# Score units of the attention stage: the row-maximum matmuls and their 0/1 stationary operands, recut from 32 to 64 partitions

A Trainium2 kernel in Tile, reviewed for correctness before it was run.

## The reference

~~~python
import numpy as np
import jax
import jax.numpy as jnp
def _softmax(x, axis=-1):
    return jax.nn.softmax(x, axis=axis)
def _gelu(x):
    return jax.nn.gelu(x, approximate=True)
def _silu(x):
    return jax.nn.silu(x)
def _sigmoid(x):
    return jax.nn.sigmoid(x)
def _layernorm(x, axis=-1, eps=1e-05):
    m = jnp.mean(x, axis=axis, keepdims=True)
    v = jnp.var(x, axis=axis, keepdims=True)
    return (x - m) / jnp.sqrt(v + eps)
def _scatter_add(tgt, idx, src, axis=0):
    return tgt.at[idx].add(src)
def _segment_sum(src, seg, n):
    return jax.ops.segment_sum(src, seg, n)
kernel_name = 'mk_sandwich_d1_jaxref_r4_7a4c79'
def setup_inputs(seed: int=0):
    np.random.seed(seed)
    _w = jnp.asarray
    def _L0_attn_setup():
        import jax, jax.numpy as jnp
        import numpy as np
        B, N, D = (8, 256, 256)
        H = 16
        HD = D // H
        key = jax.random.key(seed)
        ks = jax.random.split(key, 5)
        s = 0.02
        return {'x': jax.random.normal(ks[0], (B, N, D), dtype=jnp.float32), 'w_attn': jax.random.normal(ks[1], (D, 3 * D), dtype=jnp.float32) * s, 'b_attn': jnp.zeros((3 * D,), dtype=jnp.float32), 'w_proj': jax.random.normal(ks[2], (D, D), dtype=jnp.float32) * s, 'b_proj': jnp.zeros((D,), dtype=jnp.float32)}
    _L0_attn_in = _L0_attn_setup()
    def _L0_ffn_setup():
        import jax, jax.numpy as jnp
        import numpy as np
        D_IN, D_HID = (256, 1024)
        def _ternary(key, shape):
            return jax.random.randint(key, shape, -1, 2).astype(jnp.float32)
        def _tlin(x, w, s):
            return jnp.einsum('bsi,oi->bso', x, w) * s
        key = jax.random.key(seed)
        ks = jax.random.split(key, 12)
        inv = lambda fan: 1.0 / np.sqrt(fan).astype(np.float32)
        return {'x': jax.random.normal(ks[0], (4, 512, D_IN), dtype=jnp.float32), 'w1_w': _ternary(ks[1], (D_HID, D_IN)), 'w1_s': jax.random.uniform(ks[2], (D_HID,), dtype=jnp.float32) * inv(D_IN), 'w2_w': _ternary(ks[3], (D_HID, D_IN)), 'w2_s': jax.random.uniform(ks[4], (D_HID,), dtype=jnp.float32) * inv(D_IN), 'h1_w': _ternary(ks[5], (D_HID, D_HID)), 'h1_s': jax.random.uniform(ks[6], (D_HID,), dtype=jnp.float32) * inv(D_HID), 'h2_w': _ternary(ks[7], (D_HID, D_HID)), 'h2_s': jax.random.uniform(ks[8], (D_HID,), dtype=jnp.float32) * inv(D_HID), 'w3_w': _ternary(ks[9], (D_IN, D_HID)), 'w3_s': jax.random.uniform(ks[10], (D_IN,), dtype=jnp.float32) * inv(D_HID)}
    _L0_ffn_in = _L0_ffn_setup()
    _d = {'L0_attn_x': _L0_attn_in['x'], 'L0_attn_w_attn': _L0_attn_in['w_attn'], 'L0_attn_b_attn': _L0_attn_in['b_attn'], 'L0_attn_w_proj': _L0_attn_in['w_proj'], 'L0_attn_b_proj': _L0_attn_in['b_proj'], 'L0_ffn_w1_w': _L0_ffn_in['w1_w'], 'L0_ffn_w1_s': _L0_ffn_in['w1_s'], 'L0_ffn_w2_w': _L0_ffn_in['w2_w'], 'L0_ffn_w2_s': _L0_ffn_in['w2_s'], 'L0_ffn_h1_w': _L0_ffn_in['h1_w'], 'L0_ffn_h1_s': _L0_ffn_in['h1_s'], 'L0_ffn_h2_w': _L0_ffn_in['h2_w'], 'L0_ffn_h2_s': _L0_ffn_in['h2_s'], 'L0_ffn_w3_w': _L0_ffn_in['w3_w'], 'L0_ffn_w3_s': _L0_ffn_in['w3_s']}
    _x0 = _d['L0_attn_x']
    _d['L0_attn_x'] = jax.random.normal(jax.random.fold_in(jax.random.key(seed), 1), (1, 4096, 256), dtype=_x0.dtype)
    del _x0
    return _d
def reference(L0_attn_x, L0_attn_w_attn, L0_attn_b_attn, L0_attn_w_proj, L0_attn_b_proj, L0_ffn_w1_w, L0_ffn_w1_s, L0_ffn_w2_w, L0_ffn_w2_s, L0_ffn_h1_w, L0_ffn_h1_s, L0_ffn_h2_w, L0_ffn_h2_s, L0_ffn_w3_w, L0_ffn_w3_s):
    def _L0_attn_ref(x, w_attn, b_attn, w_proj, b_proj):
        import jax, jax.numpy as jnp
        import numpy as np
        B, N, D = (8, 256, 256)
        H = 16
        HD = D // H
        b, n, d = x.shape
        hd = d // H
        scale = hd ** (-0.5)
        qkv = x @ w_attn + b_attn
        q, k, v = jnp.split(qkv, 3, axis=-1)
        q = q.reshape(b, n, H, hd).transpose(0, 2, 1, 3)
        k = k.reshape(b, n, H, hd).transpose(0, 2, 1, 3)
        v = v.reshape(b, n, H, hd).transpose(0, 2, 1, 3)
        logits = jnp.einsum('bhqd,bhkd->bhqk', q, k) * scale
        causal = jnp.tril(jnp.ones((n, n), dtype=bool))
        logits = jnp.where(causal[None, None, :, :], logits, -jnp.inf)
        weights = jax.nn.softmax(logits, axis=-1)
        out = jnp.einsum('bhqk,bhkd->bhqd', weights, v)
        out = out.transpose(0, 2, 1, 3).reshape(b, n, d)
        return out @ w_proj + b_proj
    def _L0_ffn_ref(x, w1_w, w1_s, w2_w, w2_s, h1_w, h1_s, h2_w, h2_s, w3_w, w3_s):
        import jax, jax.numpy as jnp
        import numpy as np
        D_IN, D_HID = (256, 1024)
        def _ternary(key, shape):
            return jax.random.randint(key, shape, -1, 2).astype(jnp.float32)
        def _tlin(x, w, s):
            return jnp.einsum('bsi,oi->bso', x, w) * s
        h = jax.nn.silu(_tlin(x, w1_w, w1_s)) * _tlin(x, w2_w, w2_s)
        h = jax.nn.gelu(_tlin(h, h1_w, h1_s), approximate=False)
        h = jax.nn.gelu(_tlin(h, h2_w, h2_s), approximate=False)
        return _tlin(h, w3_w, w3_s)
    x = L0_attn_x
    x = x + _layernorm(_L0_attn_ref(_layernorm(x, axis=-1), L0_attn_w_attn, L0_attn_b_attn, L0_attn_w_proj, L0_attn_b_proj), axis=-1)
    x = x + _layernorm(_L0_ffn_ref(_layernorm(x, axis=-1), L0_ffn_w1_w, L0_ffn_w1_s, L0_ffn_w2_w, L0_ffn_w2_s, L0_ffn_h1_w, L0_ffn_h1_s, L0_ffn_h2_w, L0_ffn_h2_s, L0_ffn_w3_w, L0_ffn_w3_s), axis=-1)
    return x
_drawn_inputs = setup_inputs
def setup_inputs(seed=0):
    import zlib
    import numpy as np
    out = dict(_drawn_inputs(seed))
    spreads = {'L0_attn_b_attn': (0.0, 0.1), 'L0_attn_b_proj': (0.0, 0.1)}
    factors = {}
    for name, (base, spread) in spreads.items():
        noise = np.random.default_rng([zlib.crc32(name.encode()), seed]).standard_normal(out[name].shape)
        drawn = base * np.exp(spread * noise) if base else spread * noise
        out[name] = jnp.asarray(drawn.astype(out[name].dtype))
    for name, factor in factors.items():
        out[name] = (out[name] * factor).astype(out[name].dtype)
    return out
~~~

## The kernel before

This version passed the check below.

~~~python
from collections import deque
from contextlib import ExitStack
from itertools import cycle
import concourse.bass as bass
import concourse.tile as tile
from concourse import mybir
from concourse._compat import with_exitstack
from concourse.masks import make_identity
F32 = mybir.dt.float32
F32R = mybir.dt.float32r
AF = mybir.ActivationFunctionType
ALU = mybir.AluOpType
AX = mybir.AxisListType
PSUM = bass.MemoryType.PSUM
P = 128
QB = 512
NT = QB // P
NEG = -1.0e30
EPS = 1e-5
LAG = 2
LEAD = 3
class Background:
    BESIDE = "beside"
    def __init__(self, beside=lambda: None):
        self.work = deque()
        self.beside = beside
    def piece(self, gen):
        done = next(gen, False)
        while done == self.BESIDE:
            self.beside()
            done = next(gen, False)
        return done
    def add(self, name, gen, size, first=False):
        self.work.insert(0 if first else len(self.work), [name, gen, size])
    def step(self):
        while self.work:
            head = self.work[0]
            head[2] = max(head[2] - 1, 0)
            if self.piece(head[1]) is not False:
                return
            self.work.popleft()
    def pace(self, left):
        for _ in range(-(-sum(size for *_, size in self.work) // left)):
            self.step()
    def finish(self, name=None):
        while self.work and (name is None or any(w[0] == name for w in self.work)):
            self.step()
@with_exitstack
def sandwich_kernel(
    ctx: ExitStack,
    tc: tile.TileContext,
    x: bass.AP,
    w_attn: bass.AP,
    b_attn: bass.AP,
    w_proj: bass.AP,
    b_proj: bass.AP,
    w1: bass.AP,
    w1_s: bass.AP,
    w2: bass.AP,
    w2_s: bass.AP,
    h1: bass.AP,
    h1_s: bass.AP,
    h2: bass.AP,
    h2_s: bass.AP,
    w3: bass.AP,
    w3_s: bass.AP,
    out: bass.AP,
):
    nc = tc.nc
    S, D = x.shape
    F = w1.shape[1]
    H = 16
    HD = D // H
    HW = 32
    VW = HD + 1
    G = H // 4
    NB = S // QB
    DC = D // P
    FC = F // P
    SCALE = HD ** -0.5
    const = ctx.enter_context(tc.tile_pool(name="const", bufs=1))
    xpool = ctx.enter_context(tc.tile_pool(name="xpool", bufs=3))
    scratch = ctx.enter_context(
        tc.tile_pool(name="scratch", bufs=1, space=bass.MemoryType.DRAM)
    )
    stat = ctx.enter_context(tc.tile_pool(name="stat", bufs=3))
    def rows(src, j):
        return src[j * QB : (j + 1) * QB, :].rearrange("(t p) d -> p t d", p=P)
    def load_block(j, src=x):
        t = xpool.tile([P, NT, D], F32, tag="x", name=f"x{j}")
        nc.sync.dma_start(out=t, in_=rows(src, j))
        return t
    x1 = [
        scratch.tile([QB, D], F32, tag=f"x1_{j}", name=f"x1_{j}") for j in range(NB)
    ]
    xb = {j: load_block(j) for j in range(2)}
    flag = ctx.enter_context(tc.tile_pool(name="flag", bufs=1)).tile(
        [1, 1], mybir.dt.int32, tag="flag", name="flag"
    )
    sources = {"w1": w1, "w2": w2, "h1": h1, "h2": h2, "w3": w3}
    rounded = {
        key: scratch.tile(list(src.shape), F32, tag=f"r_{key}", name=f"r_{key}")
        for key, src in sources.items()
    }
    ident = const.tile([P, P], F32, tag="ident", name="ident")
    make_identity(nc, ident)
    neghalf = const.tile([P, NT], F32, tag="neghalf", name="neghalf")
    nc.gpsimd.memset(neghalf, -0.5)
    def layernorm_stats(src, mv, t):
        st = stat.tile([P, nc.vector.BN_STATS_DIM], F32, tag="bn", name="bn")
        nc.vector.bn_stats(st, src)
        nc.vector.bn_aggr(mv[:, t, :], st)
    def layernorm_rstd(mv):
        ve = stat.tile([P, NT], F32, tag="ve", name="ve")
        nc.vector.tensor_scalar_add(ve, mv[:, :, 1], EPS)
        rstd = stat.tile([P, NT], F32, tag="rstd", name="rstd")
        nc.gpsimd.tensor_tensor(rstd, ve, neghalf, ALU.pow)
        return rstd
    def normalize(dst, src, mv, rstd, t, engine=nc.vector):
        engine.tensor_scalar(
            dst, src, mv[:, t, 0:1], rstd[:, t : t + 1], ALU.subtract, ALU.mult
        )
    pieces = ctx.enter_context(tc.tile_pool(name="pieces", bufs=1))
    def piece(tag, name, dtype=F32):
        return pieces.tile([P, QB], dtype, tag=tag, name=name)
    def weight_pieces(key, tags):
        return {
            (c, o): piece(tag, f"{key}_{c}_{o}", F32R) for (c, o), tag in tags.items()
        }
    spare = [f"{t}{i}" for t in ("wqk", "full", "hi", "lo") for i in range(2)]
    TAGS = {key: {(c, o): spare.pop(0) for c in range(DC) for o in range(2)} for key in ("w1", "w2")}
    for key, at in (("h1", 0), ("h2", FC)):
        TAGS[key] = {(c, o): f"k{at + c}_{o}" for o in range(2) for c in range(FC)}
    def load_pieces(src, tiles):
        for (c, o), t in tiles.items():
            nc.sync.dma_start(
                out=t.bitcast(F32), in_=src[c * P : (c + 1) * P, o * QB : (o + 1) * QB]
            )
    wp = const.tile([P, DC, D], F32, tag="wp", name="wp")
    bp = const.tile([P, D], F32, tag="bp", name="bp")
    weighed = [scratch.tile([G, P, QB], F32, tag=f"av_{j}", name=f"avd_{j}") for j in range(NB)]
    inverse = [scratch.tile([H, QB], F32, tag=f"inv_{j}", name=f"invd_{j}") for j in range(NB)]
    PREP, PROJECT, NORM = 22, 20, 12
    def project(j, room):
        xj = load_block(j)
        sums = stat.tile([P, H * QB // P], F32, tag="sums", name=f"sums_{j}")
        heads = weighed[j].rearrange("g (h e) n -> (g h) e n", e=HW)
        nc.sync.dma_start(out=sums, in_=heads[:, HD, :].rearrange("h (a n) -> h a n", a=8))
        for _ in range(3):
            yield True
        nc.vector.reciprocal(sums, sums)
        yield True
        nc.sync.dma_start(out=inverse[j].rearrange("h (a n) -> (h a) n", a=8), in_=sums)
        oT, inv = room.features(j)
        for c in range(DC):
            mine = slice(8 * c, 8 * (c + 1))
            nc.sync.dma_start(out=oT[:, c, :], in_=heads[mine, 0:HD, :])
            nc.sync.dma_start(
                out=inv[:, c, :],
                in_=inverse[j][mine, None, :].to_broadcast([8, HD, QB]),
            )
        for _ in range(4):
            yield True
        for c in range(DC):
            nc.gpsimd.tensor_tensor(oT[:, c, :], oT[:, c, :], inv[:, c, :], ALU.mult)
            yield True
        for _ in range(2):
            yield True
        y = room.tokens(j)
        mv = stat.tile([P, NT, 2], F32, tag="mv", name=f"mvy_{j}")
        for half in range(0, NT, 2):
            ps = room.bank(f"py_{j}_{half}").rearrange("p (t f) -> p t f", t=2)
            for t in range(2):
                for c in range(DC):
                    nc.tensor.matmul(
                        ps[:, t, :],
                        lhsT=oT[:, c, (half + t) * P : (half + t + 1) * P],
                        rhs=wp[:, c, :],
                        start=(c == 0),
                        stop=(c == DC - 1),
                    )
                yield Background.BESIDE
            nc.vector.tensor_tensor(
                y[:, half : half + 2, :],
                ps,
                bp[:, None, :].to_broadcast([P, 2, D]),
                ALU.add,
            )
            for t in range(2):
                layernorm_stats(y[:, half + t, :], mv, half + t)
            yield True
        rstd = layernorm_rstd(mv)
        for t in range(NT):
            normalize(y[:, t, :], y[:, t, :], mv, rstd, t, nc.gpsimd)
            nc.gpsimd.tensor_tensor(y[:, t, :], y[:, t, :], xj[:, t, :], ALU.add)
            yield True
        nc.sync.dma_start(out=rows(x1[j], 0), in_=y)
        yield True
    def norm_block(j, room, done):
        xj = xb[j] = load_block(0, x1[j])
        for _ in range(3):
            yield True
        mv = stat.tile([P, NT, 2], F32, tag="mv", name=f"mvf_{j}")
        for t in range(NT):
            layernorm_stats(xj[:, t, :], mv, t)
            yield True
        rstd = layernorm_rstd(mv)
        xh = room.tokens(j)
        for t in range(NT):
            normalize(xh[:, t, :], xj[:, t, :], mv, rstd, t)
        yield True
        pts = [room.bank(f"ptf_{j}_{c}") for c in range(DC)]
        for c in range(DC):
            for t in range(NT):
                nc.tensor.transpose(
                    pts[c][:, t * P : (t + 1) * P], xh[:, t, c * P : (c + 1) * P], ident
                )
        done(pts)
        yield True
    ALL_ENGINES = {
        mybir.EngineType.PE,
        mybir.EngineType.Pool,
        mybir.EngineType.DVE,
        mybir.EngineType.Activation,
        mybir.EngineType.SP,
    }
    xT0 = const.tile([P, DC, QB], F32, tag="xT0", name="xT0")
    with ExitStack() as actx:
        aw = actx.enter_context(tc.tile_pool(name="aw", bufs=1))
        kv = actx.enter_context(tc.tile_pool(name="kv", bufs=1))
        wk2 = actx.enter_context(tc.tile_pool(name="wk2", bufs=2))
        wk1 = actx.enter_context(tc.tile_pool(name="wk1", bufs=1))
        qp = actx.enter_context(tc.tile_pool(name="qp", bufs=3))
        ep = actx.enter_context(tc.tile_pool(name="ep", bufs=5))
        ps_s = actx.enter_context(tc.tile_pool(name="ps_s", bufs=2, space=PSUM))
        ps_av = actx.enter_context(tc.tile_pool(name="ps_av", bufs=1, space=PSUM))
        ps_m = actx.enter_context(tc.tile_pool(name="ps_m", bufs=3, space=PSUM))
        def bank(name):
            return ps_m.tile([P, 512], F32, tag="m", name=name)
        def two_banks(name):
            return ps_s.tile([P, 2, QB], F32, tag="s", name=name)
        class Room:
            def bank(self, name):
                return two_banks(name)[:, 0, :]
            def features(self, j):
                return [wk1.tile([P, DC, QB], F32, tag=t, name=f"{t}_{j}") for t in ("o", "inv")]
            def tokens(self, j):
                return wk1.tile([P, NT, D], F32, tag="y", name=f"y_{j}")
        wqk = [piece(f"wqk{d}", f"wqk{d}") for d in range(DC)]
        for d in range(DC):
            nc.scalar.dma_start(out=wqk[d], in_=w_attn[d * P : (d + 1) * P, 0 : 2 * D])
        wv = aw.tile([P, DC, D], F32, tag="wv", name="wv")
        nc.scalar.dma_start(
            out=wv, in_=w_attn[:, 2 * D : 3 * D].rearrange("(c p) f -> p c f", p=P)
        )
        bv = aw.tile([P, DC], F32, tag="bv", name="bv")
        nc.scalar.dma_start(out=bv, in_=b_attn[2 * D : 3 * D].rearrange("(c p) -> p c", p=P))
        bqk = aw.tile([P, 2 * DC], F32, tag="bqk", name="bqk")
        nc.scalar.dma_start(out=bqk, in_=b_attn[0 : 2 * D].rearrange("(s p) -> p s", p=P))
        nc.vector.tensor_scalar(bqk[:, 0:DC], bqk[:, 0:DC], SCALE, None, ALU.mult)
        two = aw.tile([P, 1], F32, tag="two", name="two")
        nc.vector.tensor_reduce(
            two,
            ident.rearrange("p (h e) -> p h e", e=HW)[:, :, 0:2],
            AX.XY,
            ALU.add,
        )
        identr = aw.tile([P, P], F32R, tag="identr", name="identr")
        nc.vector.tensor_copy(identr, ident)
        ones = aw.tile([P, P], F32R, tag="ones", name="ones")
        nc.vector.tensor_copy(ones, two.to_broadcast([P, P]))
        nc.scalar.dma_start(out=wp, in_=w_proj.rearrange("(c p) f -> p c f", p=P))
        nc.scalar.dma_start(out=bp, in_=b_proj.partition_broadcast(P))
        mask = aw.tile([P, QB], F32, tag="mask", name="mask")
        nc.gpsimd.memset(mask, 0.0)
        nc.gpsimd.affine_select(
            out=mask[:, QB - P : QB],
            in_=mask[:, QB - P : QB],
            compare_op=ALU.is_ge,
            fill=NEG,
            base=0,
            pattern=[[-1, P]],
            channel_multiplier=1,
        )
        vb, qT, mT = [], {}, {}
        halves_of = {
            (s, j): scratch.tile([H, 2, 2, HD, QB], F32, tag=f"{s}_{j}", name=f"{s}_{j}")
            for s in "kq"
            for j in range(NB)
        }
        def features(j, s, c, engine):
            i = "qk".index(s)
            ps = two_banks(f"p{s}_{j}_{c}")[:, 0, :]
            for d in range(DC):
                nc.tensor.matmul(
                    ps,
                    lhsT=wqk[d][:, i * D + c * P : i * D + (c + 1) * P],
                    rhs=xTs[j][:, d, :],
                    start=(d == 0),
                    stop=(d == DC - 1),
                )
                yield Background.BESIDE
            full = piece(f"full{c % 2}", f"full{s}_{j}_{c}")
            nc.scalar.activation(
                full,
                ps,
                AF.Identity,
                bias=bqk[:, i * DC + c : i * DC + c + 1],
                scale=1.0 if i else SCALE,
            )
            hi = piece(f"hi{c % 2}", f"hi{s}_{j}_{c}")
            engine.tensor_copy(hi.bitcast(F32R), full)
            lo = piece(f"lo{c % 2}", f"lo{s}_{j}_{c}")
            engine.tensor_tensor(lo.bitcast(F32R), full, hi.bitcast(F32R), ALU.subtract)
            for half, part in enumerate((hi, lo)):
                for d in range(2):
                    at = (d, half) if i else (half, d)
                    nc.sync.dma_start(
                        out=halves_of[s, j][8 * c : 8 * (c + 1), at[0], at[1]], in_=part
                    )
        def load_rows(tag, name, key, j, h):
            t = (piece if key == "k" else query)(tag, name, F32R)
            nc.sync.dma_start(
                out=t.bitcast(F32),
                in_=halves_of[key, j][h : h + 2].rearrange("h a b d n -> (h a b d) n"),
            )
            return t
        def query(tag, name, dtype):
            return qp.tile([P, QB], dtype, tag=tag, name=name)
        def queries(j, g):
            qT[j, g] = [
                load_rows(f"q{pr}", f"q{pr}_{j}_{g}", "q", j, 4 * g + 2 * pr) for pr in range(2)
            ]
        chunks = [(n, c) for n in range(G * NB) for c in range(n // G + 1)]
        RING = 2 * NB
        kT, asked = {}, [0]
        def keys(n, c):
            for pr in range(2):
                kT[n, c, pr] = load_rows(
                    f"k{asked[0] % RING}_{pr}", f"k{n}_{c}_{pr}", "k", c, 4 * (n % G) + 2 * pr
                )
            asked[0] += 1
        def ask(n, kt):
            while asked[0] < len(chunks) and chunks[asked[0]][0] <= n + 2:
                if asked[0] >= RING and chunks[asked[0] - RING] >= (n, (kt - 1) // NT):
                    return
                keys(*chunks[asked[0]])
        xTs = {}
        def prep(j, engine=nc.gpsimd):
            xj = xb[j] if j in xb else load_block(j)
            for _ in range(3):
                yield True
            mv = stat.tile([P, NT, 2], F32, tag="mv", name=f"mv_{j}")
            for t in range(NT):
                layernorm_stats(xj[:, t, :], mv, t)
                yield True
            v_j = kv.tile([P, NT, H * VW + HD], F32, tag=f"v{j}", name=f"v{j}")
            vb.append(v_j)
            nc.gpsimd.memset(v_j[:, :, H * VW :], 0.0)
            v_heads = v_j[:, :, 0 : H * VW].rearrange("p t (h e) -> p t h e", e=VW)
            nc.gpsimd.memset(v_heads[:, :, :, HD:VW], 1.0)
            rstd = layernorm_rstd(mv)
            for t in range(NT):
                normalize(xj[:, t, :], xj[:, t, :], mv, rstd, t, engine)
                yield True
            for _ in range(3):
                yield True
            xT = xTs[j] = wk1.tile([P, DC, QB], F32, tag="T", name=f"xT_{j}")
            ps = two_banks(f"pt_{j}")
            for c in range(DC):
                for t in range(NT):
                    nc.tensor.transpose(
                        ps[:, c, t * P : (t + 1) * P], xj[:, t, c * P : (c + 1) * P], ident
                    )
            nc.scalar.copy(xT, ps)
            yield True
            for s in "kq":
                for c in range(DC):
                    yield from features(j, s, c, engine)
                    yield True
            for half in range(0, NT, 2):
                ps = two_banks(f"pv_{j}_{half}")[:, 0, :].rearrange("p (t f) -> p t f", t=2)
                for t in range(2):
                    for c in range(DC):
                        nc.tensor.matmul(
                            ps[:, t, :],
                            lhsT=xT[:, c, (half + t) * P : (half + t + 1) * P],
                            rhs=wv[:, c, :],
                            start=(c == 0),
                            stop=(c == DC - 1),
                        )
                    yield Background.BESIDE
                nc.scalar.copy(
                    v_heads[:, half : half + 2, :, 0:HD],
                    ps.rearrange("p t (h d) -> p t h d", d=HD),
                )
                yield True
        def maxima(j, g):
            mcol = mcols[g % 2]
            neg = stat.tile([P, NT, 4], F32, tag="neg", name=f"neg_{j}_{g}")
            for t in range(NT):
                mx = stat.tile([P, 4, NB], F32, tag="mx", name=f"mx_{j}_{g}_{t}")
                for c in range(j + 1):
                    n = QB if c < j else (t + 1) * P
                    yield [(j, g, t, c, pr, n, mx, neg, mcol) for pr in (1, 0)]
        class MaxUnit:
            def __init__(self, j, g, t, c, pr, n, mx, neg, mcol):
                self.at = j, g, t, c, pr
                self.n, self.mx, self.neg, self.mcol = n, mx, neg, mcol
                self.ps = {h: bank(f"pm_{j}_{g}_{t}_{c}_{h}") for h in (2 * pr, 2 * pr + 1)}
                self.diagonal = c == j
            def products(self):
                j, g, t, c, pr = self.at
                n = self.n
                for i, ps in enumerate(self.ps.values()):
                    r = slice(i * P // 2, (i + 1) * P // 2)
                    nc.tensor.matmul(
                        ps[:, 0:n],
                        lhsT=qT[j, g][pr][r, t * P : (t + 1) * P],
                        rhs=kT[G * j + g, c, pr][r, 0:n],
                        start=True,
                        stop=True,
                    )
            def finish(self):
                j, g, t, c, pr = self.at
                n = self.n
                for h, ps in self.ps.items():
                    if not self.diagonal:
                        nc.vector.tensor_reduce(
                            self.mx[:, h, c : c + 1], ps[:, 0:n], AX.X, ALU.max
                        )
                        continue
                    nc.vector.tensor_tensor_reduce(
                        out=ps[:, 0:n],
                        in0=ps[:, 0:n],
                        in1=mask[:, QB - n : QB],
                        scale=1.0,
                        scalar=-3.0e38,
                        op0=ALU.add,
                        op1=ALU.max,
                        accum_out=self.mx[:, h, c : c + 1],
                    )
                if not (self.diagonal and pr == 0):
                    return False
                neg, mcol = self.neg, self.mcol
                nc.vector.tensor_reduce(
                    neg[:, t, :], self.mx[:, :, 0 : j + 1], AX.X, ALU.max, negate=True
                )
                if t < NT - 1:
                    return False
                high = stat.tile([P, NT, 4], F32R, tag="high", name=f"high_{j}_{g}")
                nc.vector.tensor_copy(high, neg)
                col = mcol.rearrange("p t (i pr e) -> p t pr i e", i=2, pr=2)
                by_pair = [a.rearrange("p t (pr i) -> p t pr i", pr=2) for a in (neg, high)]
                nc.vector.tensor_copy(col[:, :, :, :, 0], by_pair[1])
                nc.vector.tensor_tensor(col[:, :, :, :, 1], *by_pair, ALU.subtract)
                return True
            def to_rows(self):
                j, g = self.at[:2]
                ps = two_banks(f"pmt_{j}_{g}")[:, 0, :]
                for t in range(NT):
                    nc.tensor.matmul(
                        ps[:, t * P : (t + 1) * P],
                        lhsT=self.mcol[:, t, :],
                        rhs=identr,
                        start=True,
                        stop=True,
                    )
                mrow = wk2.tile([P, QB], F32R, tag="mrow", name=f"mrow_{j}_{g}")
                nc.vector.tensor_copy(mrow, ps)
                mT[j, g] = mrow
        class ScoreUnit:
            def __init__(self, j, g, kt, pr, alone=False):
                self.at = j, g, kt, pr
                c, tt = divmod(kt, NT)
                self.k = kT[G * j + g, c, pr][:, tt * P : (tt + 1) * P]
                self.diagonal = c == j
                self.q0 = tt * P if self.diagonal else 0
                name = f"s_{j}_{g}_{kt}_{pr}"
                if alone:
                    self.ps = [bank(f"{name}_{i}") for i in range(2)]
                else:
                    both = ps_s.tile([P, 2, QB], F32, tag="s", name=name)
                    self.ps = [both[:, i, :] for i in range(2)]
                self.sources = [p[:, None, :] for p in self.ps] if alone else [both]
            def products(self):
                j, g, kt, pr = self.at
                for i in range(2):
                    r = slice(i * P // 2, (i + 1) * P // 2)
                    nc.tensor.matmul(
                        self.ps[i][:, self.q0 :],
                        lhsT=self.k[r, :],
                        rhs=qT[j, g][pr][r, self.q0 :],
                        start=True,
                        stop=False,
                    )
                for i in range(2):
                    r = slice((2 * i + pr) * HW, (2 * i + pr + 1) * HW)
                    nc.tensor.matmul(
                        self.ps[i][:, self.q0 :],
                        lhsT=ones[r, :],
                        rhs=mT[j, g][r, self.q0 :],
                        start=False,
                        stop=True,
                    )
            def finish(self):
                j, g, kt, pr = self.at
                q0 = self.q0
                e = ep.tile([P, 2, QB], F32, tag="e", name=f"e_{j}_{g}_{kt}_{pr}")
                at = 0
                for ps in self.sources:
                    n = ps.shape[1]
                    nc.scalar.activation(e[:, at : at + n, q0:], ps[:, :, q0:], AF.Exp)
                    at += n
                if self.diagonal:
                    at = e[:, :, q0 : q0 + P]
                    nc.gpsimd.affine_select(
                        out=at,
                        in_=at,
                        compare_op=ALU.is_ge,
                        fill=0.0,
                        base=0,
                        pattern=[[0, 2], [1, P]],
                        channel_multiplier=-1,
                    )
                return e
        class Values:
            def __init__(self):
                self.queue = deque()
                self.av = None
            def add(self, j, g, kt, q0, es, now):
                self.queue.append((now + LAG, j, g, kt, q0, es))
            def step(self, now):
                if not self.queue or self.queue[0][0] > now:
                    return
                _, j, g, kt, q0, es = self.queue.popleft()
                last = NT * (j + 1) - 1
                if self.av is None:
                    self.av = ps_av.tile([P, QB], F32, tag="av", name=f"av_{j}_{g}")
                for h in range(4):
                    o = (4 * g + h) * VW
                    nc.tensor.matmul(
                        self.av[h * HW : (h + 1) * HW, q0:],
                        lhsT=vb[kt // NT][:, kt % NT, o : o + HW],
                        rhs=es[h // 2][:, h % 2, q0:],
                        start=(kt == 0),
                        stop=(kt == last),
                    )
                if kt == last:
                    av_sb = wk1.tile([P, QB], F32, tag="av_sb", name=f"av_sb_{j}_{g}")
                    nc.scalar.copy(av_sb, self.av)
                    self.av = None
                    nc.sync.dma_start(out=weighed[j][g], in_=av_sb)
                    if g == G - 1 and j < NB - 1:
                        bg.add(("project", j), project(j, room), PROJECT)
        mcols = [aw.tile([P, NT, P], F32R, tag=f"mcol{i}", name=f"mcol{i}") for i in range(2)]
        for mcol in mcols:
            nc.gpsimd.memset(mcol.bitcast(F32), 0.0)
        PW = 256
        fit = aw.tile([P, PW], F32, tag="fit", name="fit")
        nc.gpsimd.memset(fit, 1.0)
        def halve_weights():
            places = [
                (key, (slice(c * P, (c + 1) * P), slice(o, o + PW)))
                for key, src in sources.items()
                for c in range(src.shape[0] // P)
                for o in range(0, src.shape[1], PW)
            ]
            loaded, done = deque(), deque()
            def load(key, at):
                w = wk2.tile([P, PW], F32, tag="wc", name="wc")
                nc.sync.dma_start(out=w, in_=sources[key][at])
                loaded.append(w)
            def store():
                key, at, hi = done.popleft()
                nc.sync.dma_start(out=rounded[key][at], in_=hi.bitcast(F32))
            load(*places[0])
            yield True
            for n, (key, at) in enumerate(places):
                if done:
                    store()
                if n + 1 < len(places):
                    load(*places[n + 1])
                w = loaded.popleft()
                hi = wk2.tile([P, PW], F32R, tag="wh", name="wh")
                nc.gpsimd.tensor_copy(hi, w)
                nc.gpsimd.tensor_tensor(w, w, hi, ALU.subtract)
                nc.gpsimd.tensor_scalar(w, w, 0.0, None, ALU.is_equal)
                nc.gpsimd.tensor_tensor(fit, fit, w, ALU.mult)
                done.append((key, at, hi))
                yield True
            store()
        def count_low():
            col = stat.tile([P, 1], F32, tag="col", name="col")
            nc.vector.tensor_reduce(col, fit, AX.X, ALU.add)
            ps = two_banks("pcol")[:, 0, :]
            nc.tensor.transpose(ps[0:1, 0:P], col, ident)
            total = stat.tile([1, 1], F32, tag="total", name="total")
            nc.vector.tensor_reduce(total, ps[0:1, 0:P], AX.X, ALU.add)
            nc.vector.tensor_scalar(flag, total, float(P * PW), None, ALU.is_lt)
        bg = Background(lambda: unit_beside())
        halving = halve_weights()
        actx.enter_context(tc.manual_schedule(engines=ALL_ENGINES))
        room = Room()
        def first_features(pts):
            for c in range(DC):
                nc.scalar.copy(xT0[:, c, :], pts[c])
        items = [(j, g) for j in range(NB) for g in range(G)]
        count = [NT * (j + 1) for j, g in items]
        first = [sum(count[:n]) for n in range(len(items) + 1)]
        stream = (pair for item in items for pair in maxima(*item))
        rows_due = deque()
        def issue(unit):
            unit.products()
            done = unit.finish()
            if done is True:
                rows_due.append((now + 4, unit))
            return done
        def rows_of(limit):
            while rows_due and rows_due[0][0] <= limit:
                rows_due.popleft()[1].to_rows()
        ahead, begun_pair, item = [], [], (0, 0)
        def unit_beside():
            j, g = item
            if not begun_pair and 1 <= j < NB - 1 and g < G - 1 and len(ahead) < NT:
                begun_pair.extend(next(stream))
                ahead.append(1)
            if begun_pair:
                issue(MaxUnit(*begun_pair.pop(0)))
        values = Values()
        W = {}
        alone = cycle((False, False, True))
        issued = now = 0
        ps = two_banks("pb")[:, 0, 0:D]
        for c in range(DC):
            nc.tensor.matmul(
                ps,
                lhsT=bv[:, c : c + 1].to_broadcast([P, P]),
                rhs=wp[:, c, :],
                start=(c == 0),
                stop=(c == DC - 1),
            )
        nc.vector.tensor_tensor(bp, bp, ps, ALU.add)
        for j in range(2):
            work = prep(j, (nc.vector, nc.gpsimd)[j])
            while bg.piece(work) is not False:
                pass
            if j == 0:
                for n in range(2):
                    queries(*items[n])
                    keys(*chunks[n])
        while issued < first[1] + LEAD:
            for args in next(stream):
                issue(MaxUnit(*args))
            issued += 1
        rows_of(now + 4)
        for n, (j, g) in enumerate(items):
            if n + 2 < len(items):
                queries(*items[n + 2])
            if g == G - 1 and j + 2 < NB:
                bg.finish(("prep", j + 2))
            if (j, g) == (NB - 2, 0):
                for key in ("w1", "w2"):
                    W[key] = weight_pieces(key, TAGS[key])
                    load_pieces(rounded[key], W[key])
            if (j, g) == (NB - 1, G - 2):
                for _ in halving:
                    pass
                bg.add(("norm", 0), norm_block(0, room, first_features), NORM)
            if (j, g) == (NB - 1, G - 1):
                W["h1"] = weight_pieces("h1", TAGS["h1"])
                load_pieces(rounded["h1"], W["h1"])
            item = j, g
            if g == G - 1:
                issued += len(ahead)
                ahead.clear()
            begun = issued
            goal = min(first[min(n + 2, len(items))] + LEAD, first[-1])
            for kt in range(count[n]):
                ask(n, kt)
                if (g, kt) == (0, 2) and j + 2 < NB:
                    bg.add(("prep", j + 2), prep(j + 2), PREP)
                due = begun + (goal - begun) * (kt + 1) // count[n] - issued
                pairs = [next(stream) for _ in range(due)]
                issued += due
                es = []
                if pairs:
                    issue(MaxUnit(*pairs[0][0]))
                es = [
                    issue(ScoreUnit(j, g, kt, pr, not pairs and next(alone)))
                    for pr in range(2)
                ]
                if pairs:
                    issue(MaxUnit(*pairs[0][1]))
                values.step(now + 1)
                for pair in pairs[1:]:
                    for args in pair:
                        issue(MaxUnit(*args))
                now += 2
                values.add(j, g, kt, max(kt - NT * j, 0) * P, es, now - 1)
                rows_of(now)
                bg.pace(count[n] - kt + count[n] * max(G - 2 - g, 0))
                if j > 0 and kt % 4 == 2 and kt < NT * j:
                    next(halving, None)
            rows_of(now + 2)
            if n == len(items) - 2:
                count_low()
        while values.queue:
            values.step(now)
            now += 1
        bg.finish()
    def load_scale(pool, src, tag):
        s = pool.tile([P, FC], F32, tag=tag, name=tag)
        nc.gpsimd.dma_start(out=s, in_=src.rearrange("(c p) -> p c", p=P))
        return s
    fs = ctx.enter_context(tc.tile_pool(name="fs", bufs=1))
    s1 = load_scale(fs, w1_s, "s1")
    s2 = load_scale(fs, w2_s, "s2")
    sh1 = load_scale(fs, h1_s, "sh1")
    sh2 = load_scale(fs, h2_s, "sh2")
    s3 = fs.tile([P, D], F32, tag="s3", name="s3")
    nc.gpsimd.dma_start(out=s3, in_=w3_s.partition_broadcast(P))
    def feed_forward(halves):
        parts = 2 if halves else 1
        with ExitStack() as fctx:
            fw = fctx.enter_context(tc.tile_pool(name="fw", bufs=1))
            f1 = fctx.enter_context(tc.tile_pool(name="f1", bufs=1))
            f2 = fctx.enter_context(tc.tile_pool(name="f2", bufs=2))
            hp = fctx.enter_context(tc.tile_pool(name="hp", bufs=2 if halves else 3))
            ps_f = fctx.enter_context(tc.tile_pool(name="ps_f", bufs=6, space=PSUM))
            ps_t = fctx.enter_context(tc.tile_pool(name="ps_t", bufs=2, space=PSUM))
            fctx.enter_context(tc.manual_schedule(engines=ALL_ENGINES))
            def single(ap):
                return ap.bitcast(F32R) if halves else ap
            class Room:
                def bank(self, name):
                    return ps_t.tile([P, QB], F32, tag="t", name=f"{name}_{parts}")
                def features(self, j):
                    return [
                        t for i in range(parts, 3) for t in activations(DC, f"oi{i}_{parts}")
                    ]
                def tokens(self, j):
                    return f1.tile([P, NT, D], F32, tag="y", name=f"yn_{j}_{parts}")
            w3_r = fw.tile([P, FC, D], F32R, tag="w3", name=f"w3_{parts}")
            w3_sb = w3_r.bitcast(F32)
            if halves:
                tiles = {**W, "h2": weight_pieces("h2", TAGS["h2"])}
                load_pieces(rounded["h2"], tiles["h2"])
            nc.sync.dma_start(
                out=w3_sb, in_=(rounded if halves else sources)["w3"].rearrange("(c p) f -> p c f", p=P)
            )
            def weights(key, oc, kc):
                if halves:
                    at = slice(oc % 4 * P, (oc % 4 + 1) * P)
                    return [tiles[key][c, oc // 4][:, at] for c in range(kc)]
                w = f2.tile([P, FC, P], F32, tag="raw", name=f"{key}_{oc}")
                src = sources[key][:, oc * P : (oc + 1) * P]
                nc.sync.dma_start(out=w[:, 0:kc, :], in_=src.rearrange("(c p) f -> p c f", p=P))
                return [w[:, c, :] for c in range(kc)]
            def activations(n, name):
                return [
                    hp.tile([P, n, QB], F32, tag=f"h{n}{p}", name=f"{name}{p}")
                    for p in "hl"[:parts]
                ]
            def settle(dst, c, full):
                if halves:
                    hi, lo = (single(d[:, c, :]) for d in dst)
                    nc.vector.tensor_copy(hi, full)
                    nc.vector.tensor_tensor(lo, full, hi, ALU.subtract)
            def chunk(dst, c, name):
                if not halves:
                    return dst[0][:, c, :]
                return f2.tile([P, QB], F32, tag="full", name=name)
            xTs = {}
            def keep_features(j):
                def done(pts):
                    xT = xTs[j] = activations(DC, f"xTf{parts}_{j}")
                    for c in range(DC):
                        nc.scalar.copy(single(xT[0][:, c, :]), pts[c])
                        if halves:
                            nc.vector.tensor_tensor(
                                single(xT[1][:, c, :]),
                                pts[c],
                                single(xT[0][:, c, :]),
                                ALU.subtract,
                            )
                return done
            def linear(key, oc, src, kc, name):
                ps = ps_f.tile([P, QB], F32, tag="f", name=name)
                w = weights(key, oc, kc)
                for c in range(kc):
                    for i, part in enumerate(src):
                        nc.tensor.matmul(
                            ps,
                            lhsT=w[c],
                            rhs=single(part[:, c, :]),
                            start=(c == 0 and i == 0),
                            stop=(c == kc - 1 and i == parts - 1),
                        )
                return ps
            room, bg = Room(), Background()
            keep_features(0)([xT0[:, c, :] for c in range(DC)])
            bg.add("project", project(NB - 1, room), PROJECT)
            for j in range(NB):
                xT = xTs[j]
                ha = activations(FC, f"ha{parts}_{j}")
                for oc in range(FC):
                    za = linear("w1", oc, xT, DC, f"za{parts}_{j}_{oc}")
                    zb = linear("w2", oc, xT, DC, f"zb{parts}_{j}_{oc}")
                    sl = f2.tile([P, QB], F32, tag="sl", name=f"sl{parts}_{j}_{oc}")
                    nc.scalar.activation(sl, za, AF.Silu, scale=s1[:, oc : oc + 1])
                    h = chunk(ha, oc, f"fa{parts}_{j}_{oc}")
                    nc.vector.scalar_tensor_tensor(
                        h, zb, s2[:, oc : oc + 1], sl, ALU.mult, ALU.mult
                    )
                    settle(ha, oc, h)
                    bg.step()
                if j + 1 < NB:
                    bg.add("norm", norm_block(j + 1, room, keep_features(j + 1)), NORM)
                src = ha
                for layer, (key, sc) in enumerate((("h1", sh1), ("h2", sh2))):
                    hb = activations(FC, f"hb{parts}_{j}_{layer}")
                    for oc in range(FC):
                        z = linear(key, oc, src, FC, f"z{parts}_{j}_{layer}_{oc}")
                        h = chunk(hb, oc, f"fb{parts}_{j}_{layer}_{oc}")
                        nc.scalar.activation(h, z, AF.Gelu, scale=sc[:, oc : oc + 1])
                        settle(hb, oc, h)
                        bg.step()
                        if j == 0:
                            bg.step()
                    src = hb
                bg.finish()
                y = f1.tile([P, NT, D], F32, tag="yf", name=f"yf{parts}_{j}")
                mv = stat.tile([P, NT, 2], F32, tag="mv", name=f"mvo{parts}_{j}")
                for t in range(NT):
                    ps = ps_f.tile([P, QB], F32, tag="f", name=f"pyf{parts}_{j}_{t}")
                    for c in range(FC):
                        for i, part in enumerate(src):
                            nc.tensor.matmul(
                                ps[:, 0:D],
                                lhsT=single(part[:, c, t * P : (t + 1) * P]),
                                rhs=(w3_r if halves else w3_sb)[:, c, :],
                                start=(c == 0 and i == 0),
                                stop=(c == FC - 1 and i == parts - 1),
                            )
                    nc.vector.tensor_tensor(y[:, t, :], ps[:, 0:D], s3, ALU.mult)
                    layernorm_stats(y[:, t, :], mv, t)
                rstd = layernorm_rstd(mv)
                for t in range(NT):
                    normalize(y[:, t, :], y[:, t, :], mv, rstd, t)
                    nc.gpsimd.tensor_tensor(y[:, t, :], y[:, t, :], xb[j][:, t, :], ALU.add)
                nc.sync.dma_start(
                    out=out[j * QB : (j + 1) * QB, :].rearrange("(t p) d -> p t d", p=P),
                    in_=y,
                )
    low = nc.values_load(flag, min_val=0, max_val=1)
    with tc.If(low < 1) as either:
        feed_forward(True)
    with either.Else():
        feed_forward(False)
def kernel(**inputs):
    import numpy as np
    import concourse.bacc as bacc
    from concourse.bass_utils import run_bass_kernel_spmd
    def given(name):
        return np.asarray(inputs["L0_" + name])
    x = given("attn_x")
    arrays = {
        "x": x.reshape(x.shape[-2:]),
        "w_attn": given("attn_w_attn"),
        "b_attn": given("attn_b_attn"),
        "w_proj": given("attn_w_proj"),
        "b_proj": given("attn_b_proj"),
    }
    for n in ("w1", "w2", "h1", "h2", "w3"):
        arrays[n + "_t"] = given(f"ffn_{n}_w").T
        arrays[n + "_s"] = given(f"ffn_{n}_s")
    arrays = {f"in_{k}_dram": np.ascontiguousarray(v) for k, v in arrays.items()}
    nc = bacc.Bacc("TRN2", target_bir_lowering=False, num_devices=1)
    args = [
        nc.dram_tensor(k, v.shape, mybir.dt.from_np(v.dtype), kind="ExternalInput").ap()
        for k, v in arrays.items()
    ]
    args.append(nc.dram_tensor("out_0_dram", x.shape[-2:], F32, kind="ExternalOutput").ap())
    with tile.TileContext(nc) as tc:
        sandwich_kernel(tc, *args)
    r = run_bass_kernel_spmd(nc, [arrays], core_ids=[0])
    return r.results[0]["out_0_dram"].reshape(x.shape)
~~~

## The change

Each score unit subtracts a row maximum by accumulating a second matmul, a 0/1 matrix times the transposed maxima `mT`, onto the key-query product. The change makes that second matmul use the same 64-partition halves as the first, so that all four matmuls of a unit share two row-tile positions of the array. One `ones` matrix becomes two, `ones[0]` and `ones[1]`, one per head pair. Each has ones only in the rows that hold the high and low parts of its own pair's maxima, and zeros that cancel the other pair's rows.

~~~diff
--- before.py
+++ after.py
@@ -257,19 +257,20 @@
         nc.scalar.dma_start(out=bv, in_=b_attn[2 * D : 3 * D].rearrange("(c p) -> p c", p=P))
         bqk = aw.tile([P, 2 * DC], F32, tag="bqk", name="bqk")
         nc.scalar.dma_start(out=bqk, in_=b_attn[0 : 2 * D].rearrange("(s p) -> p s", p=P))
         nc.vector.tensor_scalar(bqk[:, 0:DC], bqk[:, 0:DC], SCALE, None, ALU.mult)
-        two = aw.tile([P, 1], F32, tag="two", name="two")
+        two = aw.tile([P, 2], F32, tag="two", name="two")
         nc.vector.tensor_reduce(
             two,
-            ident.rearrange("p (h e) -> p h e", e=HW)[:, :, 0:2],
+            ident.rearrange("p (i pr e) -> p pr i e", i=2, pr=2)[:, :, :, 0:2],
             AX.XY,
             ALU.add,
         )
         identr = aw.tile([P, P], F32R, tag="identr", name="identr")
         nc.vector.tensor_copy(identr, ident)
-        ones = aw.tile([P, P], F32R, tag="ones", name="ones")
-        nc.vector.tensor_copy(ones, two.to_broadcast([P, P]))
+        ones = [aw.tile([P, P], F32R, tag=f"ones{pr}", name=f"ones{pr}") for pr in range(2)]
+        for pr in range(2):
+            nc.vector.tensor_copy(ones[pr], two[:, pr : pr + 1].to_broadcast([P, P]))
         nc.scalar.dma_start(out=wp, in_=w_proj.rearrange("(c p) f -> p c f", p=P))
         nc.scalar.dma_start(out=bp, in_=b_proj.partition_broadcast(P))
         mask = aw.tile([P, QB], F32, tag="mask", name="mask")
         nc.gpsimd.memset(mask, 0.0)
@@ -484,26 +485,18 @@
                     self.ps = [both[:, i, :] for i in range(2)]
                 self.sources = [p[:, None, :] for p in self.ps] if alone else [both]
             def products(self):
                 j, g, kt, pr = self.at
-                for i in range(2):
-                    r = slice(i * P // 2, (i + 1) * P // 2)
-                    nc.tensor.matmul(
-                        self.ps[i][:, self.q0 :],
-                        lhsT=self.k[r, :],
-                        rhs=qT[j, g][pr][r, self.q0 :],
-                        start=True,
-                        stop=False,
-                    )
-                for i in range(2):
-                    r = slice((2 * i + pr) * HW, (2 * i + pr + 1) * HW)
-                    nc.tensor.matmul(
-                        self.ps[i][:, self.q0 :],
-                        lhsT=ones[r, :],
-                        rhs=mT[j, g][r, self.q0 :],
-                        start=False,
-                        stop=True,
-                    )
+                for m in range(2):
+                    for i in range(2):
+                        r = slice(i * P // 2, (i + 1) * P // 2)
+                        nc.tensor.matmul(
+                            self.ps[i][:, self.q0 :],
+                            lhsT=(self.k, ones[pr])[m][r, :],
+                            rhs=(qT[j, g][pr], mT[j, g])[m][r, self.q0 :],
+                            start=(m == 0),
+                            stop=(m == 1),
+                        )
             def finish(self):
                 j, g, kt, pr = self.at
                 q0 = self.q0
                 e = ep.tile([P, 2, QB], F32, tag="e", name=f"e_{j}_{g}_{kt}_{pr}")
~~~

## The check

The check is the build for the chip, then a run in the instruction-level simulator with its race detector on. The run must end, and the outputs must be finite and agree with the reference within bounds. The ways it can end:

A. it passes
B. a data race: two accesses to the same memory (SBUF, PSUM or DRAM) that nothing orders, a PSUM bank conflict among them
C. a semaphore race: a wait that different increments can meet, or an increment or clear that is not ordered with a wait and can change what the wait sees
D. deadlock or hang: instructions wait on each other for ever, whether the build finds the cycle, the simulator stops, or the run times out
E. NaN or inf turns up in an output or on the way
F. wrong values: finite, but they differ from the reference by more than the check allows
G. a read of memory that was never written or still holds another tile's data, or an access out of bounds
H. the build refuses the kernel: no space, an operand or instruction that the hardware rules do not allow, or a check of the builder such as low-precision accumulation
I. the chip stops the program with an error

## The review, before the run

**Selector against row layout.** This is the place that deserves the least trust, because an error here gives finite wrong weights.
- `MaxUnit.finish` views `mcol` as `"p t (i pr e) -> p t pr i e"`. The high part therefore sits in column 64i + 32pr and the low part in the column after it.
- `to_rows` multiplies by `identr`, so `mrow` carries them in rows 64i + 32pr + {0, 1}.
- The new reduce reads `ident` as `"p (i pr e) -> p pr i e"`, slices `0:2` of `e`, and sums over `i` and `e`. Hence `two[p, pr]` is 1 exactly for p in {32pr, 32pr+1, 64+32pr, 64+32pr+1}.
- For pr=1, i=1 the slice `r` is 64..127. `ones[1]` is 1 at rows 96 and 97, which the old slice `(2*i+pr)*HW` = 96..127 also selected.
- For pr=0, i=1 the live rows are 64 and 65, also as before. The cases i=0 follow in the same way, and each product adds one high and one low part.

**Other pair's rows.** The 64-row slice now includes the other pair's maxima, multiplied by 0. They must be finite.
- `mcol` is fully cleared by `memset(mcol.bitcast(F32), 0.0)`.
- `neg` is a maximum of finite scores. The diagonal mask adds -1e30, but column k=q is always unmasked.
- `to_rows` runs only after the unit with `t == NT - 1` and `pr == 0`, so both pairs are complete. No NaN and no unwritten row enters.

**Reduce shape.** The input is [128, 2, 2, 2] with strides 32, 64, 1. `AX.XY` removes the last two dims and leaves [128, 2], the shape of `two`. An existing reduce into `neg[:, t, :]` already keeps one free dim. Sums are 0 or 1 in F32.

**Operand rules.** `ones[pr]` is an F32R tile written by `tensor_copy`, so it is rounded as the old one was. `two[:, pr : pr + 1].to_broadcast([P, P])` has the form already used for `bv`. K=64 at partitions 0 or 64 is the shape of the existing `self.k[r, :]` matmul, and zeros and ones are exact in F32R.

**PSUM.** The order stays m=0 for i=0,1, then m=1 for i=0,1. Each `ps[i]` is its own bank, opened with `start=(m == 0)` and closed with `stop=(m == 1)` over the same `q0:` columns. The Trainium skill's page "PSUM — Partial Sum Buffer" warns against different row tiles writing one bank × quadrant. Here both matmuls into `ps[i]` now use the same row half, which is tidier than the old mix of 64 and 32 rows.

**Ordering.** `ones0` and `ones1` are written once in the setup, before `manual_schedule`, and only read afterwards. `two` has one writer and two readers, and each tag owns its slot. The reads of `mT` cover more partitions of the same tile, so Tile's tracking applies unchanged. No semaphore is hand-written, and the PE order and number of matmuls per unit are unchanged.

**SBUF space.** One more [128, 128] F32R tile costs 512 B per partition. Attention stage, in bytes, small tiles rounded to 32:

| Pool | Bytes |
|---|---|
| `const` | 7712 |
| `xpool` | 12288 |
| `stat` | 2112 |
| `flag` | 32 |
| `pieces` (40 × 2048) | 81920 |
| `aw` | 10848 |
| `kv` | 36864 |
| `wk2` | 8192 |
| `wk1` | 18432 |
| `qp` | 12288 |
| `ep` | 20480 |
| **Total** | **211168** |

That is below the 208 KiB (212992) which the page "SBUF — State Buffer" of the Trainium skill gives as roughly usable. A firmer bound comes from the unchanged `feed_forward(True)`. Its pools (`fs` 1152, `fw` 8192, `f1` 8192, `f2` 8192, `hp` 81920) on the same base of 104064 reach 211712, and that already built. The attention stage still stays under that peak. Its `aw` pool has three small tiles against four in `fs`, so coarser padding does not reverse the comparison.

**Names.** `ones` has no other user. The new loop variable `pr` at function level shadows nothing that a closure reads.

Chances: A 95%, B 0.5%, C 0.3%, D 0.5%, E 0.3%, F 1.4%, G 0.4%, H 1.5%, I 0.1%.

Forecast: A

## The result

The version passed the check. It also gave the right result on a Trainium2 chip.

## Which parts matter

Each of these was run through the same check:

- the change without its part at lines 261 to 264 (from `two = aw.tile([P, 1], F32, tag="two", name="two")`) of the kernel before: was refused by the build ("IndexError: slice (Some(1), Some(2), None) for dimension 1 is out of range [0, 1] for [128, 1] /   line 879, in kernel: sandwich_kernel(tc, *args) /   line 272, in sandwich_kernel: nc.vector.tensor_copy(ones[pr], two[:, pr : pr + 1].to_broadcast([P, P]))")
- the change without its part at lines 270 to 271 (from `ones = aw.tile([P, P], F32R, tag="ones", name="ones")`) of the kernel before: was refused by the build ("AssertionError: Failed to broadcast [[2, 128], [1, 2]] to [128, 128] /   line 878, in kernel: sandwich_kernel(tc, *args) /   line 271, in sandwich_kernel: nc.vector.tensor_copy(ones, two.to_broadcast([P, P]))")

## Why

**Selector and row layout.** The new reduce and the writer of the maxima use the same column split.
- `MaxUnit.finish` writes through `"p t (i pr e) -> p t pr i e"`, at e = 0 and e = 1. `to_rows` turns those columns into rows 64i + 32pr + {0, 1}.
- The reduce views `ident` as `"p (i pr e) -> p pr i e"`, keeps `0:2` of `e` and sums over `i` and `e`. `two[p, pr]` is therefore 1 at rows 32pr, 32pr+1, 64+32pr and 64+32pr+1, and 0 elsewhere.
- Each 64-row slice `r` then meets exactly one high and one low row of its own pair. These are the live rows that the old slice `(2 * i + pr) * HW` met.

**Other pair's rows.** They are now multiplied by 0, so they must be finite, because 0 times NaN is NaN. `nc.gpsimd.memset(mcol.bitcast(F32), 0.0)` covers every column, and `finish` writes both pairs before it returns True, which is what queues `to_rows`. Without that clear the unused columns would be NaN in the simulator. The old 32-row slice already depended on it (not run).

**Accumulation.** The order is m = 0 for both i, then m = 1 for both i, as before. `start=(m == 0)` and `stop=(m == 1)` make one group per bank over the same `q0:` columns. A start on both would overwrite the key-query product with the maximum alone. On a chip, every key of a query would then get the same exponent, giving finite wrong weights (not run).

**Hazards.** `ones[0]` and `ones[1]` each have their own tag, one write during setup and only reads later. The wider slice of `mT[j, g]` reads more partitions of a tile already tracked. The race detector ran and reported nothing.

**Space.** The extra matrix costs 512 B per partition, and the build accepted it. The total of 211168 B in the review is a count by hand.

**Runs with a part left out.** They settle how the setup parts depend on each other.
- With the old `two`, the build stops at `two[:, pr : pr + 1]` with "out of range [0, 1] for [128, 1]".
- With the old `ones`, it stops with "Failed to broadcast [[2, 128], [1, 2]] to [128, 128]".

So the two-column `two` and the pair of matrices must come together. No run without the change in `products` is shown. By reading, `ones[r, :]` on a Python list would fail while the kernel is being traced (not run).

**What is not settled.** The check barely tests which rows the selector picks.
- `ones[pr]` is constant along its free dim, so the second matmul adds one number per query to every key's score.
- That number cancels, because `project` divides by row `HD`, the sum of the same exponentials through the 1.0 column of `v_heads`.
- With projection weights scaled by 0.02, queries and keys have variance near 0.11 and scores a standard deviation near 0.11, far from overflow in `AF.Exp`.

A selector that took the wrong pair, or none, would probably pass on these inputs (not run). That the right rows are taken rests on the index arithmetic above.

## On a chip

The version gave the right result on a Trainium2 chip, which settles that run's result. It does not show which rows the selector took, since a wrong maximum would cancel there too, and it says nothing of other inputs or timings. The Trainium skill's page "PSUM — Partial Sum Buffer" says that writes from different row tiles into one bank and quadrant can collide, depending on overlap in time. By the code, the two row halves here write different banks and both matmuls into `ps[i]` use the same half.

## The review in hindsight

The forecast was right. Matching the reduce's `(i pr e)` view against the view in `MaxUnit.finish` showed that the intended rows are taken; showing that the zero-weighted rows are finite bore more on the pass.

One step was wrong: "an error here gives finite wrong weights". It assumed that a wrong maximum survives to the output. The term is the same for every key of a query, and `project` divides by the sum of the same exponentials, so it cancels unless `AF.Exp` overflows or underflows. The lines `heads[:, HD, :]`, `nc.vector.reciprocal(sums, sums)` and `v_heads[:, :, :, HD:VW]` show this without a run. The place called least trustworthy was therefore among the least able to fail the check. Numeric risks that do not cancel include a NaN in a zero-weighted row and a wrong `start` flag, and the review closed both.

## What to carry to other kernels

When a matmul's contraction is widened and zeros mask the added rows, check that every added row is written and finite, since zero does not cancel NaN. Check that the selector and the code that lays out the rows use the same split of the index. When one buffer is split into variants, change its source's shape and all its readers together: the two runs that left out the source's new shape or the new copies from it were both refused by the build. Before ranking a risk, ask whether the output depends on it at all: a per-query shift before a normalised softmax cancels while the exponentials neither overflow nor underflow, so a pass on small scores says little about its value, and larger scores can still need the right one.
